# A change to a kernel

A Trainium2 kernel in raw Bass. Each change is traced through the code before it is run; then its result is given, and at the end why.

## The inputs

The reference program's inputs, by name, type and shape:

~~~text
L0_attn_x: float32 [4, 1024, 128]
L0_attn_qkv_w: float32 [384, 128]
L0_attn_qkv_b: float32 [384]
L0_attn_out_w: float32 [128, 128]
L0_attn_out_b: float32 [128]
L0_ffn_ws1: float32 [128, 128]
L0_ffn_bs1: float32 [128]
L0_ffn_ws2: float32 [128, 128]
L0_ffn_bs2: float32 [128]
L0_ffn_We1: float32 [31, 128, 128]
L0_ffn_Be1: float32 [31, 128]
L0_ffn_We2: float32 [31, 128, 128]
L0_ffn_Be2: float32 [31, 128]
L0_ffn_Wr: float32 [128, 31]
L0_ffn_br: float32 [31]
~~~

## The kernel

This version passes the check below. Parts that the changes do not touch are left out, as marked.

~~~python
from contextlib import ExitStack
import concourse.bass as bass
from concourse import mybir
F32 = mybir.dt.float32
BF16 = mybir.dt.bfloat16
I32 = mybir.dt.int32
U32 = mybir.dt.uint32
ALU = mybir.AluOpType
ACT = mybir.ActivationFunctionType
AXX = mybir.AxisListType.X
P = 128
LN_EPS = 1e-5
# ... lines 13 to 15 left out
def macaron_kernel(nc, x_in, qkv_w, qkv_b, out_w, out_b, ws1, bs1, ws2, bs2,
                   we1, be1, we2, be2, wr, br, out):
    BATCH, SEQ, D = x_in.shape
# ... lines 19 to 22 left out
    TILES = BATCH * SEQ // P
    GROUPS = 2
    GT = TILES // GROUPS
    BT = SEQ // P
    QUADS = GT // 4
# ... lines 28 to 47 left out
    with ExitStack() as ctx:
        def sb(name, shape, dt=F32):
            return ctx.enter_context(nc.sbuf_tensor(name, shape, dt))
        def sem(name):
            return ctx.enter_context(nc.semaphore(name))
        bank = [ctx.enter_context(nc.psum_tensor(f"bank{i}", [P, 512], F32)) for i in range(8)]
        experts = sb("experts", [P, E, W_COLS])
        be1_rows = sb("be1_rows", [E, F])
        be2_aug = sb("be2_aug", [P, 4, D])
        wr_sb = sb("wr_sb", [P, E])
        br_all = sb("br_all", [P, E])
        ws1_sb = sb("ws1_sb", [P, F])
        ws2_sb = sb("ws2_sb", [P, D])
        bs1_col = sb("bs1_col", [P, 1])
        attn_wT = sb("attn_wT", [P, 4, D])
        bias_parts = sb("bias_parts", [1, 3, 4 * D], BF16)
        bias3 = sb("bias3", [3, 4 * D], BF16)
        ident = sb("ident", [P, P])
        tri = sb("tri", [P, P])
        before = sb("before", [P, P], BF16)
        ones = sb("ones", [P, P], BF16)
        head_mask = sb("head_mask", [P, HEADS, HA])
        expert_ids = sb("expert_ids", [P, E], BF16)
        row_id = sb("row_id", [P, 1])
        x = sb("x", [P, TILES, D])
        xn = sb("xn", [P, TILES, D])
        xnT = sb("xnT", [P, GT * P])
        sharedT = sb("sharedT", [P, GT * P])
        def norm_buffers(name, n):
            return [sb(f"{name}_stats", [P, n, 6])] + [
                sb(f"{name}_{what}", [P, n], I32 if what == "bits" else F32)
# ... lines 79 to 85 stand in the diff
        logits = sb("logits", [P, GT, RP])
        probs = sb("probs", [P, GT, RP])
        row_max = sb("row_max", [P, GT])
        row_sum = sb("row_sum", [P, GT])
        top = sb("top", [P, GT, 8])
        top_id = sb("top_id", [P, GT, 8], U32)
        top_idf = sb("top_idf", [P, GT, TOPK], BF16)
        one_hot = sb("one_hot", [P, GT, TOPK, E], BF16)
        hot_slots = sb("hot_slots", [P, GT, TOPK, E])
        chosen_a = sb("chosen_a", [P, GT, E], BF16)
        chosen = sb("chosen", [P, GT, E], BF16)
        gates = sb("gates", [P, GT, RP])
        gatesT = sb("gatesT", [P, QUADS, P])
        half_gate = sb("half_gate", [P, TILES, TOPK])
        count_i = sb("count_i", [P, E], I32)
        count_t = sb("count_t", [P, E], I32)
        run_tiles = sb("run_tiles", [P, E])
        run_end = sb("run_end", [P, E])
        run_base = sb("run_base", [P, E])
        zero_row = sb("zero_row", [P, E])
        slot_of = sb("slot_of", [P, GT, E])
        slot_f = sb("slot_f", [P, GT, TOPK])
        slots = sb("slots", [P, TILES, TOPK], U32)
        ended = sb("ended", [P, E])
        tile_expert = sb("tile_expert", [P, 1])
# ... lines 111 to 127 left out
        kv = w_ring[:].rearrange("p r u w -> p (r u w)")[:, 0:2 * HEADS * HA * HD].rearrange(
            "p (b h e d) -> p b h e d", b=2, e=HA, d=HD)
        weighed = hot_slots[:].rearrange("p t k e -> p (t k e)")[:, 0:HEADS * HA * HD].rearrange(
            "p (h e d) -> p h e d", e=HA, d=HD)
        num_den = sb("num_den", [P, HEADS, HA])
        den = sb("den", [P, HEADS])
        den_inv = sb("den_inv", [P, HEADS])
        attn_o = sb("attn_o", [P, D])
        q_oT = sb("q_oT", [P, 2, P])
        state = sb("state", [P, HEADS * HA])
        x_loaded = [sem(f"x_loaded{g}") for g in range(GROUPS)]
        x_early_loaded = sem("x_early_loaded")
        wr_loaded = sem("wr_loaded")
        router_w_loaded = sem("router_w_loaded")
        attn_w_loaded = sem("attn_w_loaded")
        experts_loaded = sem("experts_loaded")
        bias_split = sem("bias_split")
        bias_loaded = sem("bias_loaded")
        zeros_made = sem("zeros_made")
        slots_zeroed = [sem(f"slots_zeroed{g}") for g in range(GROUPS)]
        consts_made = sem("consts_made")
        pool_step = sem("pool_step")
        dve_step = sem("dve_step")
        w_transposed = sem("w_transposed")
        xn_ready = sem("xn_ready")
# ... lines 153 to 159 stand in the diff
        chosen_ready = sem("chosen_ready")
        gates_ready = sem("gates_ready")
        counts_done = sem("counts_done")
        ranks_done = sem("ranks_done")
        slots_ready = sem("slots_ready")
        tile_expert_ready = sem("tile_expert_ready")
        expert_row_done = sem("expert_row_done")
        shared_h_done = sem("shared_h_done")
        sharedT_ready = sem("sharedT_ready")
        gates_transposed = sem("gates_transposed")
        gatesT_ready = sem("gatesT_ready")
        shared_out_done = sem("shared_out_done")
        shared_out_read = sem("shared_out_read")
        router_done = sem("router_done")
        xs_scattered = [sem(f"xs_scattered{g}") for g in range(GROUPS)]
        xs_loaded = [sem(f"xs_loaded{r}") for r in range(RING)]
        xs_transposed = sem("xs_transposed")
        xsT_ready = sem("xsT_ready")
        weights_copied = sem("weights_copied")
        h_done = sem("h_done")
        hT_ready = sem("hT_ready")
        y_done = sem("y_done")
        ys_ready = sem("ys_ready")
        ys_stored = [sem(f"ys_stored{r}") for r in range(RING)]
        y_gathered = [sem(f"y_gathered{r}") for r in range(2)]
# ... lines 185 to 192 left out
        kv_ready = sem("kv_ready")
        kv_ready_pool = sem("kv_ready_pool")
        sums_done = sem("sums_done")
        sums_read = sem("sums_read")
        state_done = sem("state_done")
        state_ready = sem("state_ready")
# ... lines 199 to 212 left out
        def chunk_steps(eng, q, step):
# ... lines 214 to 217 left out
            with eng.Fori(0, loops) as i:
# ... lines 219 to 221 left out
                step(first + c, 0, False, c == CHUNKS - 1)
        def of_chunk(chunks, c, i):
            if isinstance(i, int):
                return chunks[:, c + RING * i, :, :]
            return chunks[:, bass.ds(i * RING + c, 1), :, :].rearrange("p c u d -> p (c u) d")
        def wait_chunks(eng, semaphore, n, i, each=1):
            if isinstance(i, int):
                if n + RING * i > 0:
                    eng.wait_ge(semaphore, each * (n + RING * i))
            else:
                eng.wait_ge(semaphore, i * (RING * each) + each * n)
        def normed_by_act(q, j):
            return j % 2 == 1 or (q >= GROUPS and j < EARLY_QUADS)
        def xn_count(q, j):
            return sum(normed_by_act(p, i) == normed_by_act(q, j)
                       for p in range(q + 1) for i in range(QUADS) if p < q or i <= j)
        def norm_count(q, early=False):
            return sum(1 if p == 1 else 2 for p in range(q + 1)) - (1 if early else 0)
        def xnT_bank(q, j):
            return bank[0 if q >= GROUPS and j <= EARLY_QUADS else j % 2]
        def softmax_parts(q):
            parts = [(0, GT)] if q == 1 else [(0, EARLY), (EARLY, GT)]
            before = sum(1 if p == 1 else 2 for p in range(q))
            return [(a, b, before + i + 1) for i, (a, b) in enumerate(parts)]
# ... lines 246 to 252 stand in the diff
                eng.wait_ge(sums_done, CUTS * (n - 1))
# ... lines 254 to 266 stand in the diff
            def load(dst, src, done):
                sp.dma_start(dst, src).then_inc(done, 16)
            def zero_slots(g):
                sp.dma_start(xs_rows[g].rearrange("(t p) d -> p t d", p=P),
                             zeros.unsqueeze(1).broadcast_to([P, SLOT_TILES, D])).then_inc(slots_zeroed[g], 16)
            load(x[:, 0:EARLY, :], x_tok[:, 0:EARLY, :], x_early_loaded)
            load(wr_sb[:], wr, wr_loaded)
            load(x[:, EARLY:GT, :], x_tok[:, EARLY:GT, :], x_loaded[0])
            load(br_all[:], br.unsqueeze(0).broadcast_to([P, E]), router_w_loaded)
            load(ws1_sb[:], ws1, router_w_loaded)
            load(ws2_sb[:], ws2, router_w_loaded)
            load(bs1_col[:], bs1.unsqueeze(1), router_w_loaded)
            load(be1_rows[:], be1, router_w_loaded)
            load(attn_rows[:, 0:3, :], qkv_w.rearrange("(c p) d -> p c d", p=P), attn_w_loaded)
            load(attn_rows[:, 3, :], out_w, attn_w_loaded)
            load(bias_row[:, 0:3 * D], qkv_b.unsqueeze(0), attn_w_loaded)
            load(bias_row[:, 3 * D:4 * D], out_b.unsqueeze(0), attn_w_loaded)
            sp.wait_ge(zeros_made, 2)
            for j in range(4):
                load(be2_aug[RP * j:RP * j + E, j, :], be2, router_w_loaded)
                load(be2_aug[RP * j + E:RP * j + RP, j, :], bs2.unsqueeze(0), router_w_loaded)
            load(x[:, GT:2 * GT, :], x_tok[:, GT:2 * GT, :], x_loaded[1])
            zero_slots(0)
            load(experts[:, :, 0:F], we1.rearrange("e d f -> d e f"), experts_loaded)
            load(experts[:, :, F:2 * F], we2.rearrange("e f d -> f e d"), experts_loaded)
# ... lines 292 to 315 left out
        def _(pool):
# ... lines 317 to 341 left out
            pool.affine_select(out=head_mask[:], in_=head_mask[:], compare_op=ALU.is_ge, fill=0.0, base=HD - 1,
                               pattern=[[HD, HEADS], [0, HA]], channel_multiplier=-1).then_inc(consts_made, 1)
            def scatter(q, row):
                g, t, k = q % GROUPS, row // TOPK, row % TOPK
                if row == 0:
                    pool.wait_ge(slots_zeroed[g], 16)
                for i, (a, b) in enumerate(SLOT_PARTS):
                    if row == TOPK * a:
                        pool.wait_ge(slots_ready, len(SLOT_PARTS) * q + i + 1)
                n = g * GT + t
                pool.indirect_dma_start(xs_rows[g], bass.IndirectOffsetOnAxis(slots[:, n, k:k + 1], 0),
                                        xn[:, n, :], None).then_inc(xs_scattered[g], 16)
            def gather(q, row):
                g, t, k = q % GROUPS, row // TOPK, row % TOPK
                if row == 0:
                    for r, n in enumerate(stored_before((q + 1) * CHUNKS)):
                        pool.wait_ge(ys_stored[r], 16 * n)
                n = q * QUADS + t // 4
                if row % (4 * TOPK) == 0 and n >= 2:
                    pool.wait_ge(y_gathered[n % 2], 16 * 4 * TOPK * (n // 2))
                pool.indirect_dma_start(y_tok[:, g * GT + t, k, :], None, ys_rows[g],
                                        bass.IndirectOffsetOnAxis(slots[:, g * GT + t, k:k + 1], 0)
                                        ).then_inc(y_gathered[n % 2], 16)
            for move, q in ((scatter, 0), (scatter, 1), (gather, 0)):
                for row in range(GT * TOPK):
# ... lines 367 to 373 stand in the diff
                for row in range(MOVES * GT, GT * TOPK):
                    move(q, row)
            for move, q in ((scatter, GROUPS + 1), (gather, GROUPS), (gather, GROUPS + 1)):
                for row in range(GT * TOPK):
                    move(q, row)
        @block.scalar
        def _(act):
            def copy(dst, src):
                return act.activation(dst, src, ACT.Copy)
            def normed(g, j):
                n = g * QUADS + j
                act.wait_ge(norm_ready, n + 1)
                if n >= 1:
                    act.wait_ge(xa_transposed, n)
                for i in range(4):
                    ins = act.activation(xa[:, i, :], x[:, g * GT + 4 * j + i, :], ACT.Identity,
                                         bias=shift4[:, i:i + 1], scale=rstd4[:, i:i + 1])
                ins.then_inc(xa_ready, 1)
            def turned(g, j):
                n = g * QUADS + j
                act.wait_ge(xa_transposed, n + 1)
                if n == 0:
                    for r in range(RING):
                        act.wait_ge(ys_stored[r], 16 * stored_before(GROUPS * CHUNKS)[r])
                copy(xaT[:, n % 2, :], bank[0][:]).then_inc(xaT_ready, 1)
# ... lines 399 to 410 left out
            def group_rows(q, j, rows):
                for t in [4 * j + i for i in rows]:
                    n = (q % GROUPS) * GT + t
                    ins = act.activation(xn[:, n, :], x[:, n, :], ACT.Identity,
# ... lines 415 to 422 left out
            def route(q):
                g = q % GROUPS
                if q == 0:
                    act.wait_ge(group_norm_ready, norm_count(q, early=True))
                    for j in range(EARLY_QUADS):
                        if normed_by_act(q, j):
                            group_rows(q, j, range(4)).then_inc(xn_ready_act, 1)
# ... lines 430 to 435 left out
                for j in range(early, QUADS):
                    if normed_by_act(q, j):
                        group_rows(q, j, range(4)).then_inc(xn_ready_act, 1)
# ... lines 439 to 487 left out
            def attend(g):
# ... lines 489 to 498 left out
                def early_rows(k):
                    q = GROUPS + g
                    if 0 <= k < 2 * EARLY_QUADS:
# ... lines 502 to 505 left out
                        if k % 2:
                            ins.then_inc(xn_ready_act, 1)
# ... lines 508 to 538 left out
        def _(pe):
            pe.wait_ge(consts_made, 1)
            def quad(g, j):
                n = g * QUADS + j
                pe.wait_ge(xa_ready, n + 1)
                if n >= 1:
                    pe.wait_ge(xaT_ready, n)
                for i in range(4):
                    ins = pe.transpose(bank[0][:, i * P:(i + 1) * P], xa[:, i, :], ident[:])
                ins.then_inc(xa_transposed, 1)
# ... lines 549 to 558 left out
            def turn_group(q, j):
                pe.wait_ge(xn_ready_act if normed_by_act(q, j) else xn_ready, xn_count(q, j))
# ... lines 561 to 566 left out
                for i in range(4):
                    ins = pe.transpose(xnT_bank(q, j)[:, i * P:(i + 1) * P],
                                       xn[:, (q % GROUPS) * GT + 4 * j + i, :], ident[:])
                ins.then_inc(xn_transposed, 1)
            def route(q):
# ... lines 572 to 588 left out
                for j in range(early, QUADS):
                    turn_group(q, j)
                ins = group_logits(4 * early, GT)
                ins.then_inc(logits_done, 1)
                if q == 0:
                    pe.wait_ge(attn_w_loaded, 16 * N_ATTN_W)
                    pe.wait_ge(router_w_loaded, 16 * N_ROUTER_W)
                    pe.transpose(bank[3][:, 0:E], be1_rows[:], ident[0:E, 0:E])
                    for c in range(4):
                        ins = pe.transpose(bank[2][:, c * P:(c + 1) * P], attn_rows[:, c, :], ident[:])
                    ins.then_inc(w_transposed, 1)
                def shared_h(j):
                    if j >= 2:
                        pe.wait_ge(sharedT_ready, q * QUADS + j - 1)
                    pe.matmul(bank[j % 2][:], ws1_sb[:], xnT[:, 512 * j:512 * j + 512],
                              start=True, stop=True).then_inc(shared_h_done, 1)
                def shared_out(j):
                    pe.wait_ge(sharedT_ready, q * QUADS + j + 1)
                    for i in range(4):
                        t = 4 * j + i
                        pe.matmul(bank[2 + j][:, i * P:(i + 1) * P], sharedT[:, t * P:(t + 1) * P], ws2_sb[:],
                                  start=i == 0, stop=False, skip_group_check=True)
                shared_h(0)
                shared_h(1)
                if q == 0:
# ... lines 614 to 627 stand in the diff
                ins.then_inc(counts_done, 1)
                pe.matmul(bank[7][:, 0:GT * E], before[:], chosen[:].rearrange("p t e -> p (t e)"),
                          start=True, stop=False, skip_group_check=True)
                for s in range(1, GT):
# ... lines 632 to 637 stand in the diff
                    pe.wait_ge(xaT_ready, QUADS + 1)
                for j in range(QUADS):
                    ins = pe.transpose(bank[0][:, j * P:(j + 1) * P],
                                       gates[:, 4 * j:4 * j + 4, :].rearrange("p t e -> p (t e)"), ident[:])
                ins.then_inc(gates_transposed, 1)
# ... lines 643 to 651 stand in the diff
                for j in range(QUADS):
                    for i in range(4):
                        ins = pe.matmul(bank[2 + j][:, i * P:(i + 1) * P], gatesT[:, j, :], be2_aug[:, i, :],
# ... lines 655 to 661 stand in the diff
                    wait_chunks(pe, xsT_ready, C - 1, i)
                    for u in range(CH):
                        ins = pe.transpose(bank[C % 2][:, u * P:(u + 1) * P], xs_in[:, r, u, :], ident[:])
                    ins.then_inc(xs_transposed, 1)
                def down(C, i):
                    wait_chunks(pe, hT_ready, C + 1, i)
                    wait_chunks(pe, ys_ready, C - 1, i)
                    for u in range(CH):
                        ins = pe.matmul(bank[4 + C % 2][:, u * P:(u + 1) * P], hT[:, C % 2, u * P:(u + 1) * P],
                                        w_ring[:, C % RING, u, F:2 * F], start=True, stop=True)
                    ins.then_inc(y_done, 1)
                def step(C, i, head, tail):
                    if head:
                        transposes(C, i)
                    if not tail:
                        transposes(C + 1, i)
                    wait_chunks(pe, xsT_ready, C + 1, i)
                    wait_chunks(pe, weights_copied, C + 1, i)
                    wait_chunks(pe, hT_ready, C - 1, i)
                    for u in range(CH):
                        ins = pe.matmul(bank[2 + C % 2][:, u * P:(u + 1) * P], w_ring[:, C % RING, u, 0:F],
                                        xsT[:, C % 2, u * P:(u + 1) * P], start=True, stop=True)
                    ins.then_inc(h_done, 1)
                    if not head:
                        down(C - 1, i)
                    if tail:
                        down(C, i)
                chunk_steps(pe, q, step)
            def attend(g):
                first = g * GT
                burst0 = g * (GT + 1)
# ... lines 693 to 701 stand in the diff
                                  kv[:, n % 2, a:b, :, :].rearrange("p h e d -> p (h e d)"),
# ... lines 703 to 708 stand in the diff
                def burst(t):
                    n = burst0 + t
                    if t > 0:
                        pe.wait_ge(attn_o_ready, first + t)
                    if n >= 1:
                        pe.wait_ge(x_attended, first + max(t - 1, 0))
                        pe.wait_ge(q_oT_ready, n)
                    if t < GT:
                        pe.wait_ge(features_ready, first + t + 1)
                        ins = pe.transpose(bank[7][:, 0:P], qk[:, (first + t) % 2, 0:D], ident[:])
                    if t > 0:
                        ins = pe.transpose(bank[7][:, P:2 * P], attn_o[:], ident[:])
                    ins.then_inc(q_o_transposed, 1)
                    if 1 <= t < GT - 2:
                        project(g, t + 2)
                    pe.wait_ge(q_oT_ready, n + 1)
                    if t % BT and t < GT:
                        done = (first + t) - (first + t) // BT
                        pe.wait_ge(state_ready, done)
                        if done > 1:
                            pe.wait_ge(carried_read, done - 1)
                        pe.matmul(bank[6][:, 0:HEADS * HA], q_oT[:, 0, :], state[:], start=True, stop=True
                                  ).then_inc(carried_done, 1)
                    if t > 0:
                        o = bank[7][:, 2 * P:3 * P]
# ... lines 734 to 736 left out
                if g == 0:
                    pe.wait_ge(bias_loaded, 16)
                    quad(0, 0)
# ... lines 740 to 745 left out
                for t in range(GT):
                    if t % 4 == 1 and t + 3 < GT:
                        quad(g, t // 4 + 1)
# ... lines 749 to 766 left out
        def _(dve):
# ... lines 768 to 774 left out
            def norm_stage(k, first, lo, hi, bufs):
# ... lines 776 to 780 left out
                elif k == 1:
                    dve.tensor_tensor(a, s[:, :, 1], s[:, :, 4], ALU.subtract)
                    dve.tensor_tensor(b, s[:, :, 2], s[:, :, 5], ALU.add)
                    ins = dve.tensor_tensor(r, s[:, :, 1], s[:, :, 4], ALU.add)
                elif k == 2:
                    dve.tensor_scalar(m, r, 0.5, None, ALU.mult)
                    dve.tensor_scalar(v, b, 1.0 / D, LN_EPS, ALU.mult, ALU.add)
                    ins = dve.scalar_tensor_tensor(out=f, in0=a, scalar=0.25, in1=a,
                                                   op0=ALU.mult, op1=ALU.mult)
                elif k == 3:
                    ins = dve.tensor_tensor(v, v, f, ALU.add)
# ... lines 792 to 795 left out
                elif k == 6:
                    ins = dve.tensor_scalar(bits, f, -1.0, float(RSQRT_SEED), ALU.mult, ALU.add)
                elif k < 16:
                    y = y0 if k < 10 else r
                    if (k - 7) % 3 == 0:
                        ins = dve.tensor_tensor(a, y, y, ALU.mult)
                    elif (k - 7) % 3 == 1:
                        ins = dve.scalar_tensor_tensor(out=b, in0=a, scalar=-0.5, in1=v, op0=ALU.mult, op1=ALU.mult)
                    else:
                        ins = dve.scalar_tensor_tensor(out=r, in0=b, scalar=1.5, in1=y, op0=ALU.add, op1=ALU.mult)
                else:
                    ins = dve.scalar_tensor_tensor(out=sh, in0=m, scalar=-1.0, in1=r,
                                                   op0=ALU.mult, op1=ALU.mult)
# ... lines 809 to 819 left out
            def group_rows(q, a, b):
                first = (q % GROUPS) * GT
                for j in range(a, b):
                    if normed_by_act(q, j):
                        continue
                    for t in range(4 * j, 4 * j + 4):
                        ins = dve.tensor_scalar(xn[:, first + t, :], x[:, first + t, :], group_norm[1][:, t:t + 1],
                                                group_norm[3][:, t:t + 1], ALU.subtract, ALU.mult)
                    ins.then_inc(xn_ready, 1)
            def group_stats(q):
# ... lines 830 to 838 left out
                elif q == 1:
                    dve.wait_ge(x_loaded[1], 16)
                    dve.wait_ge(xn_ready_act, xn_count(0, QUADS - 1))
# ... lines 842 to 859 left out
            def softmax(q, lo, hi, n):
# ... lines 861 to 867 left out
                link(dve.tensor_tensor(lg, raw, br_all[:].unsqueeze(1).broadcast_to([P, hi - lo, E]), ALU.add))
                link(dve.tensor_reduce(row_max[:, lo:hi], lg, AXX, ALU.max))
                dve.tensor_tensor(lg, lg, per_tile(row_max[:, lo:hi]), ALU.subtract).then_inc(exp_asked, 1)
                if q == 0 and hi == GT:
                    dve.wait_ge(w_transposed, 1)
                    dve.tensor_copy(experts[:, :, 2 * F], bank[3][:, 0:E]).then_inc(consts_made, 1)
                dve.wait_ge(exp_done, n)
                link(dve.tensor_reduce(row_sum[:, lo:hi], pr, AXX, ALU.add))
                link(dve.reciprocal(row_sum[:, lo:hi], row_sum[:, lo:hi]))
                link(dve.tensor_tensor(pr, pr, per_tile(row_sum[:, lo:hi]), ALU.mult))
                for t in range(lo, hi):
                    ins = dve.max(top[:, t, :], probs[:, t, 0:E])
                link(ins)
                for t in range(lo, hi):
                    ins = dve.max_index(top_id[:, t, :], top[:, t, :], probs[:, t, 0:E])
                first = (q % GROUPS) * GT
                link(dve.tensor_scalar(half_gate[:, first + lo:first + hi, :], top[:, lo:hi, 0:TOPK], 0.5, None,
                                       ALU.mult))
                link(dve.tensor_copy(top_idf[:, lo:hi, :], top_id[:, lo:hi, 0:TOPK]))
                link(dve.tensor_tensor(one_hot[:, lo:hi, :, :],
                                       top_idf[:, lo:hi, :].unsqueeze(3).broadcast_to([P, hi - lo, TOPK, E]),
                                       expert_ids[:].unsqueeze(1).unsqueeze(1).broadcast_to([P, hi - lo, TOPK, E]),
                                       ALU.is_equal))
            def route(q):
                g = q % GROUPS
                first = g * GT
                def link(ins):
                    link_filled(q, ins)
                group_stats(q)
# ... lines 897 to 909 stand in the diff
                    dve.wait_ge(router_w_loaded, 16 * N_ROUTER_W)
                for part in softmax_parts(q):
                    softmax(q, *part)
                link(dve.tensor_tensor(chosen_a[:], one_hot[:, :, 0, :], one_hot[:, :, 1, :], ALU.add))
                dve.tensor_tensor(chosen[:], chosen_a[:], one_hot[:, :, 2, :], ALU.add).then_inc(chosen_ready, 1)
                dve.wait_ge(chosen_ready, q + 1)
                dve.tensor_tensor(gates[:, :, 0:E], probs[:, :, 0:E], chosen[:], ALU.mult).then_inc(gates_ready, 1)
                dve.wait_ge(counts_done, q + 1)
                link(dve.tensor_scalar(count_i[:], bank[6][:, 0:E], float(P - 1), None, ALU.add))
                link(dve.tensor_scalar(count_t[:], count_i[:], 7, None, ALU.logical_shift_right))
                link(dve.tensor_copy(run_tiles[:], count_t[:]))
                link(dve.tensor_tensor_scan(run_end[:], run_tiles[:], zero_row[:], 0.0, ALU.add, ALU.add))
                dve.tensor_scalar(ended[:], run_end[:], row_id[:, 0:1], None, ALU.is_le)
                link(dve.tensor_tensor(run_base[:], run_end[:], run_tiles[:], ALU.subtract))
                link(dve.tensor_reduce(tile_expert[:], ended[:], AXX, ALU.add))
                dve.tensor_scalar(tile_expert[:], tile_expert[:], float(E - 1), None, ALU.min
                                  ).then_inc(tile_expert_ready, 1)
                link(dve.tensor_scalar(run_base[:], run_base[:], float(P), None, ALU.mult))
                dve.wait_ge(ranks_done, q + 1)
                for a, b in SLOT_PARTS:
                    link(dve.tensor_tensor(slot_of[:, a:b, :],
                                           bank[7][:, a * E:b * E].rearrange("p (t e) -> p t e", e=E),
                                           run_base[:].unsqueeze(1).broadcast_to([P, b - a, E]), ALU.add))
                    link(dve.tensor_tensor(hot_slots[:, a:b, :, :], one_hot[:, a:b, :, :],
                                           slot_of[:, a:b, :].unsqueeze(2).broadcast_to([P, b - a, TOPK, E]),
# ... lines 935 to 941 stand in the diff
                    dve.wait_ge(shared_out_done, q * QUADS + j + 1)
                    xq = x[:, first + 4 * j:first + 4 * j + 4, :].rearrange("p t d -> p (t d)")
# ... lines 944 to 950 stand in the diff
                    ins = dve.tensor_copy(bias_parts[:, k, :], bias_row[:])
                    if k < 2:
                        link(ins)
                        link(dve.tensor_copy(bias_part[:], bias_parts[:, k, :]))
                        link(dve.tensor_tensor(bias_row[:], bias_row[:], bias_part[:], ALU.subtract))
                ins.then_inc(bias_split, 1)
            def run_experts(q):
                g = q % GROUPS
                def expert_ids_of(c, n, i):
                    at = g * P + c * CH
                    at = slice(at, at + n * CH) if isinstance(i, int) else bass.ds(i * (RING * CH) + at, n * CH)
                    _, ids = nc.values_load_multi_w_load_instructions(
                        expert_tab[0:1, at], engines=(mybir.EngineType.DVE,), min_val=0, max_val=E - 1,
                        skip_runtime_bounds_check_because="the table's values are capped at E - 1")
                    return {c + k: ids[k * CH:(k + 1) * CH] for k in range(n)}
                def weights(C, i):
                    wait_chunks(dve, y_done, C - RING + 1, i)
                    for u, e in enumerate(ids[C - q * CHUNKS]):
                        ins = dve.tensor_copy(w_ring[:, C % RING, u:u + 1, :], experts[:, bass.ds(e, 1), :])
                    ins.then_inc(weights_copied, 1)
                def turned(C, i):
                    wait_chunks(dve, xs_transposed, C + 1, i)
                    wait_chunks(dve, h_done, C - 1, i)
                    dve.tensor_copy(xsT[:, C % 2, :], bank[C % 2][:, 0:CH * P]).then_inc(xsT_ready, 1)
                ids = {}
# ... lines 976 to 999 left out
            def add_choice(q, j, k, tiles=range(4)):
# ... lines 1001 to 1004 left out
                for t in [first + i for i in tiles]:
                    ins = dve.scalar_tensor_tensor(out=x[:, t, :], in0=y_tok[:, t, k, :],
                                                   scalar=half_gate[:, t, k:k + 1], in1=x[:, t, :],
                                                   op0=ALU.mult, op1=ALU.add)
# ... lines 1009 to 1028 left out
                    dve.tensor_copy(rstd4[:], quad_norm[3][:])
                    dve.tensor_copy(shift4[:], quad_norm[8][:]).then_inc(norm_ready, 1)
            def attend(g):
                first = g * GT
                BEFORE_OUTER = 13
                early_step = [0]
                def early_stage(t, k):
                    if k == 0 and t >= STATS_LAG:
                        dve.wait_ge(x_attended, first + t - STATS_LAG + 1)
                        landed = mark(norm_stage(0, first, t - STATS_LAG, t - STATS_LAG + 1, group_norm))
                        if t - STATS_LAG < EARLY:
                            early_step[0] = landed
                    stage = 1 + 8 * (t - EARLY - STATS_LAG) + 2 * (k - 1)
                    if k > 0 and 0 < stage < NORM_STAGES:
                        for i in range(stage, stage + 2):
                            dve.wait_ge(dve_step, early_step[0])
                            if i == NORM_STAGES - 1:
                                dve.wait_ge(xn_ready_act, xn_count(GROUPS + g - 1, QUADS - 1))
                            ins = norm_stage(i, first, 0, EARLY, group_norm)
                            if i == NORM_STAGES - 1:
                                ins.then_inc(group_norm_ready, 1)
                            else:
                                early_step[0] = mark(ins)
                def gap(t, k):
                    early_stage(t, k)
# ... lines 1054 to 1061 stand in the diff
                        j = (t + 3) // 4 + 1
                        if j < QUADS:
                            quad_stage(g, j, 5 * ((t + 3) % 4) + k)
                    elif g == 0 and t >= GT - 4:
                        quad_stage(1, 0, 5 * (t - GT + 4) + k)
                def apply(t):
                    n = first + t
                    qh = qk[:, n % 2, 0:D].rearrange("p (h d) -> p h d", h=HEADS)
                    for c, (a, b) in enumerate(HEAD_CUTS):
                        s = bank[2 + c][:, 0:(b - a) * HA * HD].rearrange("p (h e d) -> p h e d", e=HA, d=HD)
                        dve.wait_ge(sums_done, CUTS * n + c + 1)
                        dve.tensor_tensor(weighed[:, a:b, :, :], s,
                                          qh[:, a:b, :].unsqueeze(2).broadcast_to([P, b - a, HA, HD]), ALU.mult
                                          ).then_inc(sums_read, 1)
                    gap(t, 1)
                    dve.wait_ge(sums_read, CUTS * (n + 1))
                    summed = mark(dve.tensor_reduce(num_den[:], weighed[:], AXX, ALU.add))
                    gap(t, 2)
                    dve.wait_ge(dve_step, summed)
                    if t % BT:
                        dve.wait_ge(carried_done, n - n // BT)
                        nd = num_den[:].rearrange("p h e -> p (h e)")
                        ins = dve.tensor_tensor(nd, nd, bank[6][:, 0:HEADS * HA], ALU.add)
                        ins.then_inc(carried_read, 1)
                        gap(t, 3)
                        dve.wait_ge(carried_read, n - n // BT)
                    else:
                        gap(t, 3)
                    guarded = mark(dve.tensor_scalar(den[:], num_den[:, :, HD], DEN_EPS, None, ALU.max))
                    gap(t, 4)
                    dve.wait_ge(dve_step, guarded)
                    inverted = mark(dve.reciprocal(den_inv[:], den[:]))
                    if t % BT != BT - 1:
                        dve.wait_ge(state_done, n + 1)
                        dve.tensor_tensor(state[:], bank[5][:, 0:HEADS * HA],
                                          head_mask[:].rearrange("p h e -> p (h e)"), ALU.mult
                                          ).then_inc(state_ready, 1)
                    dve.wait_ge(dve_step, inverted)
                    if n >= 1:
                        dve.wait_ge(q_o_transposed, g * (GT + 1) + t + min(t, 1))
                    dve.tensor_tensor(attn_o[:].rearrange("p (h e) -> p h e", h=HEADS), num_den[:, :, 0:HD],
                                      den_inv[:].unsqueeze(2).broadcast_to([P, HEADS, HD]), ALU.mult
# ... lines 1104 to 1112 stand in the diff
                if layer == 0:
                    route(0)
                    route(1)
                    split_biases()
                run_experts(2 * layer)
                run_experts(2 * layer + 1)
                for g in range(GROUPS):
                    if layer == 0:
                        attend(g)
                        route(GROUPS + g)
                    else:
                        for j in range(QUADS):
                            for k in range(TOPK - 1):
                                link(add_choice(GROUPS + g, j, k))
                            add_choice(GROUPS + g, j, TOPK - 1).then_inc(x_final, 1)
_INS = ['L0_attn_x', 'L0_attn_qkv_w', 'L0_attn_qkv_b', 'L0_attn_out_w', 'L0_attn_out_b',
        'L0_ffn_ws1', 'L0_ffn_bs1', 'L0_ffn_ws2', 'L0_ffn_bs2', 'L0_ffn_We1', 'L0_ffn_Be1',
        'L0_ffn_We2', 'L0_ffn_Be2', 'L0_ffn_Wr', 'L0_ffn_br']
def kernel(**inputs):
    import numpy as _np
    import concourse.bacc as _bacc
    from concourse import mybir as _mybir
    from concourse.bass_utils import run_bass_kernel_spmd as _run
    nc = _bacc.Bacc("TRN2", target_bir_lowering=False, num_devices=1)
    arrays, args = {}, []
# ... lines 1138 to 1146 left out
~~~

## The check

Each version is built for the chip and then run in the instruction-level simulator with its race detector on. The run must end, and the outputs must be finite and agree with the reference within bounds. A version can fail by a data race, a semaphore race, a deadlock, NaN or inf, wrong values, a read of memory that it has not written, or a refusal by the build. The simulator fills memory that was never written with NaN and refuses most reads of bytes that still belong to an earlier tile.

## Change 1, to the kernel above

~~~diff
--- before.py
+++ after.py
@@ -79,7 +79,6 @@
                 for what in ("mean", "var", "rstd", "a", "b", "bits", "bits_value", "shift")]
         group_norm = norm_buffers("group", GT)
         quad_norm = norm_buffers("quad", 4)
-        scratch_col = sb("scratch_col", [P, 1])
         exp_table = sb("exp_table", [P, 1])
         rstd4 = sb("rstd4", [P, 4])
         shift4 = sb("shift4", [P, 4])
@@ -153,7 +152,6 @@
         xn_ready_act = sem("xn_ready_act")
         xn_transposed = sem("xn_transposed")
         xnT_ready = sem("xnT_ready")
-        residual_ready = sem("residual_ready")
         logits_done = sem("logits_done")
         exp_asked = sem("exp_asked")
         exp_done = sem("exp_done")
@@ -246,7 +244,7 @@
         def logits_bank(q, t):
             return bank[7 if q != 1 and t >= EARLY else 6]
         MOVES = 2
-        DVE_OUTERS = 1
+        OUTERS_BY_DVE = [0]
         def outer(eng, n):
             eng.wait_ge(features_ready, n + 1)
             if n >= 2:
@@ -254,13 +252,13 @@
             k = qk[:, n % 2, D:2 * D].rearrange("p (h d) -> p h d", h=HEADS)
             eng.tensor_tensor(kv[:, n % 2, :, :, :], k.unsqueeze(2).broadcast_to([P, HEADS, HA, HD]),
                               v_aug[:, n % 2, :, :].unsqueeze(3).broadcast_to([P, HEADS, HA, HD]), ALU.mult
-                              ).then_inc(kv_ready if n % GT < DVE_OUTERS else kv_ready_pool, 1)
+                              ).then_inc(kv_ready if n in OUTERS_BY_DVE else kv_ready_pool, 1)
         def wait_outer(eng, n):
-            g, t = n // GT, n % GT
-            if t < DVE_OUTERS:
-                eng.wait_ge(kv_ready, g * DVE_OUTERS + t + 1)
+            by_dve = sum(m <= n for m in OUTERS_BY_DVE)
+            if n in OUTERS_BY_DVE:
+                eng.wait_ge(kv_ready, by_dve)
             else:
-                eng.wait_ge(kv_ready_pool, g * (GT - DVE_OUTERS) + t - DVE_OUTERS + 1)
+                eng.wait_ge(kv_ready_pool, n + 1 - by_dve)
         block = ctx.enter_context(nc.Block())
         @block.sync
         def _(sp):
@@ -367,7 +365,7 @@
                     move(q, row)
             for g, move, q in ((0, gather, 1), (1, scatter, GROUPS)):
                 for t in range(GT):
-                    if t >= DVE_OUTERS:
+                    if g * GT + t not in OUTERS_BY_DVE:
                         outer(pool, g * GT + t)
                     for row in range(MOVES * t, MOVES * t + MOVES):
                         move(q, row)
@@ -614,14 +612,10 @@
                     pe.wait_ge(consts_made, 3)
                 else:
                     pe.wait_ge(shared_out_read, q * QUADS)
-                for j in range(QUADS - 2):
+                before_ranks = 1 if q >= GROUPS else 2
+                for j in range(before_ranks):
                     shared_h(j + 2)
                     shared_out(j)
-                if q > 0:
-                    shared_out(QUADS - 2)
-                    shared_out(QUADS - 1)
-                if q == GROUPS:
-                    quad(1, 0)
                 pe.wait_ge(chosen_ready, q + 1)
                 for t in range(GT):
                     ins = pe.matmul(bank[6][:, 0:E], ones[:], chosen[:, t, :], start=t == 0, stop=t == GT - 1)
@@ -632,6 +626,12 @@
                     ins = pe.matmul(bank[7][:, s * E:GT * E], ones[:], chosen[:, 0:GT - s, :].rearrange("p t e -> p (t e)"),
                               start=False, stop=s == GT - 1, skip_group_check=True)
                 ins.then_inc(ranks_done, 1)
+                for j in range(before_ranks, QUADS):
+                    if j + 2 < QUADS:
+                        shared_h(j + 2)
+                    shared_out(j)
+                if q == GROUPS:
+                    quad(1, 0)
                 pe.wait_ge(gates_ready, q + 1)
                 pe.wait_ge(sharedT_ready, (q + 1) * QUADS)
                 if q == GROUPS:
@@ -643,9 +643,6 @@
                 pe.wait_ge(tile_expert_ready, q + 1)
                 pe.matmul(bank[6][0:1, P:2 * P], tile_expert[:], ident[:], start=True, stop=True
                           ).then_inc(expert_row_done, 1)
-                if q == 0:
-                    shared_out(QUADS - 2)
-                    shared_out(QUADS - 1)
                 if q == GROUPS:
                     project(1, 0)
                 pe.wait_ge(gatesT_ready, q + 1)
@@ -655,7 +652,7 @@
                                         start=False, stop=True, skip_group_check=True)
                     ins.then_inc(shared_out_done, 1)
             def run_experts(q):
-                pe.wait_ge(router_done, 2 * (q // 2 + 1))
+                pe.wait_ge(shared_out_read, QUADS * GROUPS * (q // GROUPS + 1))
                 def transposes(C, i):
                     r = C % RING
                     pe.wait_ge(xs_loaded[r], 16 * (C // RING + 1) + (i * 16 if not isinstance(i, int) else 0))
@@ -693,9 +690,9 @@
                 def running_sums(t):
                     n = first + t
                     wait_outer(pe, n)
-                    if t == 0:
-                        pe.wait_ge(shared_out_read, QUADS * (GROUPS + g))
                     for c, (a, b) in enumerate(HEAD_CUTS):
+                        if t == 0:
+                            pe.wait_ge(shared_out_read, QUADS * (GROUPS + g - 1) + c + 1)
                         if n >= 1:
                             pe.wait_ge(sums_read, CUTS * (n - 1) + c + 1)
                         pe.matmul(bank[2 + c][:, 0:(b - a) * HA * HD], tri[:],
@@ -703,6 +700,8 @@
                                   start=True, stop=True).then_inc(sums_done, 1)
                     if n >= 1:
                         pe.wait_ge(state_ready, n - n // BT)
+                    if t == 0:
+                        pe.wait_ge(shared_out_read, QUADS * (GROUPS + g))
                     pe.matmul(bank[5][:, 0:HEADS * HA], qk[:, n % 2, D:2 * D],
                               v_aug[:, n % 2, :, :].rearrange("p h e -> p (h e)"), start=t % BT == 0,
                               stop=True, skip_group_check=True).then_inc(state_done, 1)
@@ -897,13 +896,6 @@
                 if q >= GROUPS:
                     dve.wait_ge(xs_scattered[g], 16 * GT * TOPK * (q // GROUPS))
                 group_rows(q, 0 if q == 1 else EARLY_QUADS, QUADS)
-                def add_normed():
-                    dve.wait_ge(xn_ready, xn_count(q, QUADS - 2))
-                    dve.wait_ge(xn_ready_act, xn_count(q, QUADS - 1))
-                    xg = x[:, first:first + GT, :]
-                    dve.scalar_tensor_tensor(out=xg, in0=xn[:, first:first + GT, :], scalar=0.5, in1=xg,
-                                             op0=ALU.mult, op1=ALU.add).then_inc(residual_ready, 1)
-                    dve.wait_ge(residual_ready, q + 1)
                 fill(q)
                 fill(q)
                 if q == 0:
@@ -935,7 +927,6 @@
                                            ALU.mult))
                     link(dve.tensor_reduce(slot_f[:, a:b, :], hot_slots[:, a:b, :, :], AXX, ALU.add))
                     dve.tensor_copy(slots[:, first + a:first + b, :], slot_f[:, a:b, :]).then_inc(slots_ready, 1)
-                add_normed()
                 dve.wait_ge(expert_row_done, q + 1)
                 link(dve.tensor_copy(expert_tab[0:1, g * P:g * P + P], bank[6][0:1, P:2 * P]))
                 for j in range(QUADS):
@@ -944,7 +935,11 @@
                     dve.scalar_tensor_tensor(out=xq, in0=bank[2 + j][:], scalar=0.5, in1=xq,
                                              op0=ALU.mult, op1=ALU.add).then_inc(shared_out_read, 1)
                 dve.wait_ge(shared_out_read, QUADS * (q + 1))
-                dve.tensor_copy(scratch_col[:], row_max[:, 0:1]).then_inc(router_done, 1)
+                dve.wait_ge(xn_ready, xn_count(q, QUADS - 2))
+                dve.wait_ge(xn_ready_act, xn_count(q, QUADS - 1))
+                xg = x[:, first:first + GT, :]
+                dve.scalar_tensor_tensor(out=xg, in0=xn[:, first:first + GT, :], scalar=0.5, in1=xg,
+                                         op0=ALU.mult, op1=ALU.add).then_inc(router_done, 1)
                 dve.wait_ge(router_done, q + 1)
             def split_biases():
                 for k in range(3):
@@ -1054,8 +1049,8 @@
                     if t == 0 and k == 0 and g == 0:
                         for i in range(QUAD_STAGES):
                             quad_stage(g, 1, i)
-                            if i == BEFORE_OUTER and DVE_OUTERS:
-                                outer(dve, first)
+                            if i == BEFORE_OUTER and 0 in OUTERS_BY_DVE:
+                                outer(dve, 0)
                     elif t == 0 and k == 4 and g == 1:
                         quad_stage(g, 1, QUADS_AHEAD)
                     elif 0 < t <= GT - 8:
@@ -1104,9 +1099,7 @@
                                       ).then_inc(attn_o_ready, 1)
                 for t in range(GT):
                     gap(t, 0)
-                    if t == 0 and g == 1 and DVE_OUTERS:
-                        outer(dve, first)
-                    if t + 1 < DVE_OUTERS:
+                    if first + t + 1 in OUTERS_BY_DVE:
                         outer(dve, first + t + 1)
                     apply(t)
             for layer in range(2):
~~~

### Trace

1. Hunks in diff order.
- `scratch_col` and semaphore `residual_ready` are removed.
- `DVE_OUTERS = 1` becomes `OUTERS_BY_DVE = [0]`. `outer` and `wait_outer` choose between `kv_ready` and `kv_ready_pool` by list membership.
- Pool loop: `outer(pool, n)` now runs for every n except 0, so n = 16 moves to Pool.
- PE `route`: `before_ranks` (1 for q >= 2, else 2) pairs of `shared_h`/`shared_out` run before the counts and ranks (banks 6, 7). The rest, and `quad(1, 0)`, follow `ranks_done`.
- The q == 0 late `shared_out` pair goes. PE `run_experts` waits on `shared_out_read` instead of `router_done`.
- `running_sums(0)`: one wait per bank 2+c, and the full wait before bank 5.
- DVE `route`: `add_normed` goes from before the `shared_out_read` loop. The residual add now comes after it and increments `router_done`.
- DVE `attend`: outer 16 is no longer issued there.

2. Sizes: banks `2 + j` for j < QUADS and the unchanged bank 5 point to QUADS = 4, GT = 16, TILES = 32. TOPK is 3, from `one_hot[:, :, 2, :]`.

3. Outer counts. Are increments and waits matched? n = 0: DVE increments `kv_ready` to 1, and `wait_outer` wants `by_dve` = 1. n = 1: Pool's first, and the wait is 1 + 1 - 1 = 1. n = 15 wants 15. n = 16 wants 16, and Pool has issued 1..16. n = 31 wants 31. Each semaphore has one incrementing engine, so no other increment can meet a wait. In `attend`, `first + t + 1 in OUTERS_BY_DVE` is never true, and outer 0 comes once from `if i == BEFORE_OUTER and 0 in OUTERS_BY_DVE`.

4. Outer 16 on Pool: overwrite hazard? It writes `kv[:, 0]`, last read for n = 14. `eng.wait_ge(sums_done, CUTS * (n - 1))` gives CUTS * 15, all cuts of tiles 0 to 14. Its inputs wait for `features_ready` 17. All operands are SBUF, as Pool needs, and Pool already runs this instruction for the other tiles.

5. DVE loses its own `features_ready` 17 wait. Does `apply(0)` of g = 1 still read `qk[:, 0, 0:D]` in order? It waits `sums_done` CUTS*16 + 1; PE issues that matmul after `wait_outer(pe, 16)`; Pool issued outer 16 after `features_ready` 17. The chain is the one every t >= 1 uses.

6. Could Pool block for ever at outer 16, now ahead of scatter rows 0 and 1 of q = 2? `features_ready` 17 needs `project(1, 0)`, which sits in PE `route(2)` behind `tile_expert_ready` and the gates transposes. DVE `route(2)` waits `xs_scattered[0]` at 16*48, met by the scatter of q = 0. Any fill needing gathered rows of q = 1 is served before this loop, since `range(MOVES * GT, GT * TOPK)` finishes the gather. Nothing shown in route(2) needs the scatter of q = 2, so no cycle appears.

7. PE reorder, q = 0 and 1: `shared_h(2)`, `shared_out(0)`, `shared_h(3)`, `shared_out(1)`, counts, ranks, then `shared_out(2)` and `(3)`. Each waits `sharedT_ready` q*4 + j + 1. At q = 0, banks 4 and 5 are written earlier than before, ahead of the gates transposes. No printed q = 0 line uses them earlier; the early logits are in 6 and 7.

8. q = 2: `shared_h(2)`, `shared_out(0)`, counts, ranks, then `shared_h(3)`, `shared_out(1..3)`, `quad(1, 0)`. `shared_h(3)` rewrites bank 1 after `sharedT_ready` q*4 + 2, so quad 1 has been read. `quad` rewrites bank 0 after `shared_out(2)` waited q*4 + 3, so `shared_h(2)`'s output has been read. The gates transposes into bank 0 wait `xaT_ready` QUADS + 1. Closed for the banks.

9. Does the late `shared_h(3)` make a cycle with ACT? PE now waits `chosen_ready` first; that needs `exp_done` from ACT. A cycle exists only if ACT serves the fourth shared quad before its exp. ACT's order stands in left-out lines 439 to 487, so this stays open. ACT otherwise sees `shared_h`, `quad` and gates work in the same relative order as before.

10. Accumulation: `start=i == 0` clears bank 2 + j once, the later column slices overwrite, and the bias matmul with `start=False` accumulates. The Trainium skill's PSUM page says `first_mm` clears the `has_written` bits of only the output's own bank, in the written quadrants. Matmuls in 6 and 7 between therefore disturb nothing.

11. DVE now writes `xq` before its wait on `xn_ready_act`. Does ACT still read x in `group_rows`? `dve.wait_ge(shared_out_done, q * QUADS + j + 1)` comes first. PE raised it after every `turn_group`, which waited `xn_ready_act` or `xn_ready` up to `xn_count(q, j)`. ACT's last quad 3 and DVE's quad 2 are both covered, so ACT's reads have finished.

12. The residual add reads x after `dve.wait_ge(shared_out_read, QUADS * (q + 1))`, and xn after both xn waits. It writes once per q and increments `router_done` once, so the value still reaches q + 1. The following `router_done` wait orders later DVE readers. Only the order of two additions changes. Scatter reads xn, as the add does, so no conflict.

13. PE `run_experts`: q = 0 and 1 want 8, q = 2 and 3 want 16. Eight reads of banks 2 to 5 precede 8. Bank 0 is released by `gatesT_ready`, bank 1 by `sharedT_ready`. PE no longer waits for the residual add, but its matmuls wait `weights_copied`, which DVE issues after its own `router_done` wait. So ACT's later hT and ys work stays behind it too.

14. `running_sums(0)`: g = 0 wants 5 + c; reads 5 to 8 belong to route(1), already satisfied. g = 1 wants 9 + c: the read of bank 2 + c in route(2) is number 8 + c + 1. Bank 5 is read as number 12, and its wait stands before the state matmul. Could bank 7 be rewritten while DVE reads ranks? `shared_out_read` 9 already follows all of DVE's rank reads. The order of `burst(0)` is in left-out lines, but the wait on 12 still ends `running_sums(0)`.

15. Removed names: no printed line of the new version uses `scratch_col`, `residual_ready` or `DVE_OUTERS`. The left-out lines cannot be checked.

16. Weighing: counts, banks and operand order close in the printed code. The riskiest new access is the early `xq` write against ACT's reads of x, closed by the `shared_out_done` wait behind `turn_group`. The remaining doubt is ACT's exp order against the fourth shared quad for q >= 2, which would be a deadlock. The forecast is a pass.

Verdict before the run: it passes the check (chance of passing: 82 in 100).

### Result

The version passed the check.

## Why change 1 passed

A near version failed with a data race:

~~~text
PsumBankConflict: PSUM bank conflict (core 0): PE WRITE(bank5) and the earlier DVE READ(bank5) both use PSUM bank 5, partitions 0-31, and nothing orders them: the earlier instruction is DVE instruction #968 and engine PE is only synchronized with DVE instructions through #967.
[cut]
~~~

From that version to this one:

~~~diff
--- before.py
+++ after.py
@@ -701,4 +701,6 @@
                     if n >= 1:
                         pe.wait_ge(state_ready, n - n // BT)
+                    if t == 0:
+                        pe.wait_ge(shared_out_read, QUADS * (GROUPS + g))
                     pe.matmul(bank[5][:, 0:HEADS * HA], qk[:, n % 2, D:2 * D],
                               v_aug[:, n % 2, :, :].rearrange("p h e -> p (h e)"), start=t % BT == 0,
~~~

The place most easily broken is the split wait in `running_sums(0)`. The old single wait on `QUADS * (GROUPS + g)` stood before every bank. Now bank `2 + c` waits only for `QUADS * (GROUPS + g - 1) + c + 1`.

For g = 1 these values are 9 + c. Route(2) reads banks 2, 3, 4 and 5 as numbers 9, 10, 11 and 12. The state matmul writes `bank[5]`, so it needs 12. `HEAD_CUTS` is not printed; with three cuts, likely, the loop stops at 11. `state_ready` does not help, because those increments come from earlier applies. The added `pe.wait_ge(shared_out_read, QUADS * (GROUPS + g))` supplies 12. For g = 0 it wants 8, which PE already awaited in `run_experts`.

The near version lacks exactly that line. Its message names a PE write and a DVE read of bank 5, with PE synchronized through #967 and the read being #968. Likely these are the bank 4 and bank 5 residual reads.

The deciding rule is the message's: accesses by two engines to one PSUM bank and quadrant must be ordered. The Trainium skill's PSUM page agrees and says that the chip raises `PSUM_COLLISION` instead of stalling. The near version on a chip: not run.

The trace in hindsight. The forecast was right. Step 14 decided it: bank 5 is read as number 12, and its own wait stands before the state matmul. Recounted, the g = 1 waits are 9 + c and then 12, and the g = 0 waits are 5 + c and then 8. Step 16 ranked the early `xq` write as riskiest; the near run shows that bank 5 was the tighter place.



Step 9 left ACT's order open, and step 14 left the place of `burst(0)` open, both on left-out lines. The pass settles that neither stops or races the run in the simulator. Step 13's remark on ACT's "hT and ys work" rested on lines not printed, and step 15 could not search the left-out lines.

To carry over. When one wait ahead of several PSUM banks is split into a wait per bank, list every bank written after the old wait, including those outside the loop, and match each to the count of its own last read.
